# A change to a kernel

A Trainium2 kernel in raw Bass. Each change is traced through the code before it is run; then its result is given, and at the end why.

## The inputs

From the reference program:

~~~python
kernel_name = 'mk_adaln_d1_jaxref_r8_c58ec4'
~~~

The reference program's inputs, by name, type and shape:

~~~text
L0_attn_x: float32 [8, 512, 128]
L0_attn_wq: float32 [1024, 128]
L0_attn_wk: float32 [1024, 128]
L0_attn_wv: float32 [1024, 128]
L0_attn_wo: float32 [128, 1024]
L0_ffn_g_shared: float32 [128]
L0_ffn_W1_s: float32 [2, 128, 512]
L0_ffn_b1_s: float32 [2, 512]
L0_ffn_W2_s: float32 [2, 512, 128]
L0_ffn_b2_s: float32 [2, 128]
L0_ffn_g_routed: float32 [128]
L0_ffn_W1_r: float32 [8, 128, 512]
L0_ffn_b1_r: float32 [8, 512]
L0_ffn_W2_r: float32 [8, 512, 128]
L0_ffn_b2_r: float32 [8, 128]
L0_ffn_centroids: float32 [128, 8]
L0_c: float32 [8, 128]
L0_wmod: float32 [128, 768]
~~~

## The kernel

This version passes the check below. Parts that the changes do not touch are left out, as marked.

~~~python
from contextlib import ExitStack
import concourse.bass as bass
from concourse import mybir
F32 = mybir.dt.float32
F32R = mybir.dt.float32r
ACT = mybir.ActivationFunctionType
ALU = mybir.AluOpType
AX = mybir.AxisListType
ds = bass.ds
P = 128
BATCH, SEQ, C = 8, 512, 128
HEADS, DH = 16, 64
CHUNKS = HEADS
GT = SEQ // HEADS
NPOS = GT * CHUNKS
QUADS = BATCH * SEQ // P
GQ = P // GT
QB = SEQ // P
IT = NPOS // P
KQ = GQ * IT
PAIR = 2
KN = PAIR * KQ
GN = PAIR * GQ
E_S, E_R, HID = 2, 8, 512
E = E_S + E_R
HT = HID // P
EPS_LN = 1e-5
EPS_RMS = float(2.0 ** -23)
NEG = -1.0
TOPK = 2
RING_S, RING_T, RING_P = 2, 2, 4
STEPS = QUADS // PAIR
T_LAG = 3
Q_AT, K_AT, V_AT = (4, 11), (0, 8), 0
Y_AT = 10
RING_G, RING_O = 4, 3
class Count:
    def __init__(self, eng, n):
        self.eng, self.n = eng, n
    def __call__(self, sem, per, count):
        if isinstance(self.n, int):
            if self.n * per + count > 0:
                self.eng.wait_ge(sem, self.n * per + count)
        else:
            self.eng.wait_ge(sem, self.n * per + count)
def chain(eng, sem):
    seen = [0]
    def link(ins):
        seen[0] += 1
        ins.then_inc(sem, 1)
        eng.wait_ge(sem, seen[0])
    return link
def prepare(nc, t, dram):
    with ExitStack() as ctx:
        sem = lambda name: ctx.enter_context(nc.semaphore(name))
        sb = lambda name, shape, dt=F32: ctx.enter_context(nc.sbuf_tensor(name, shape, dt))
# ... lines 57 to 67 left out
        pmod = ctx.enter_context(nc.psum_tensor("pmod", [P, 2, 512], F32))
        pT = ctx.enter_context(nc.psum_tensor("pT", [P, 2, 512], F32))
        pm = ctx.enter_context(nc.psum_tensor("pm", [P, 2, BATCH], F32))
        block = ctx.enter_context(nc.Block())
        @block.sync
        def _(sp):
            sp.dma_start(cT[:], dram["cT"]).then_inc(loaded_c, 16)
            sp.dma_start(wmod[:], dram["wmod"]).then_inc(loaded_c, 16)
            sp.dma_start(t["x"][:], dram["x"].rearrange("(q p) c -> p q c", p=P)).then_inc(loaded_x, 16)
            for name in ("wq", "wk", "wv", "wo"):
                sp.dma_start(t[name][:], dram[name + "T"]).then_inc(loaded_w, 16)
            sp.wait_ge(loaded_w, 4 * 16)
            sp.wait_ge(loaded_x, 16)
        @block.gpsimd
        def _(pool):
            link = chain(pool, pchain)
            link(pool.memset(t["ident"][:], 0.0))
            pool.affine_select(out=t["ident"][:], in_=t["ident"][:], compare_op=ALU.not_equal, fill=1.0,
                               base=0, pattern=[[-1, P]], channel_multiplier=1).then_inc(ident_ready, 1)
            link(pool.memset(t["hT"][:, QUADS:QUADS + 2, :], 0.0))
        @block.scalar
        def _(act):
            act.wait_ge(loaded_c, 32)
            act.activation(ec[:], cT[:], ACT.Exp, scale=NEG).then_inc(exp_c, 1)
            for b in range(BATCH):
                act.wait_ge(modB_done, b + 1)
                act.activation(t["modB"][:, :, b, :], pmod[:, b % 2, :].rearrange("p (k c) -> p k c", c=C),
                               ACT.Copy).then_inc(modB_copied, 1)
            act.wait_ge(var_ready, 1)
            act.activation(t["rstd"][:], t["var"][:], ACT.Sqrt).then_inc(std_ready, 1)
        @block.tensor
        def _(pe):
            pe.wait_ge(silu_ready, 1)
            for k in range(2):
                mm = pe.matmul(pm[:, k, :], wmod[:, k * C:(k + 1) * C], sc[:], start=True, stop=True)
            mm.then_inc(modT_done, 1)
            pe.wait_ge(silu_ready, 2)
            for b in range(BATCH):
                if b >= 2:
                    pe.wait_ge(modB_copied, b - 1)
                pe.matmul(pmod[:, b % 2, :], scB[:, b, :], wmod[:, 2 * C:6 * C], start=True,
                          stop=True).then_inc(modB_done, 1)
            pe.wait_ge(ident_ready, 1)
            for b in range(BATCH):
                pe.wait_ge(z_ready, b + 1)
                if b >= 2:
                    pe.wait_ge(hT_ready, b - 1)
                for q in range(QB):
                    mm = pe.transpose(pT[:, b % 2, q * P:(q + 1) * P], z[:, b % 2, q, :], t["ident"][:])
                mm.then_inc(zT_done, 1)
        @block.vector
        def _(dve):
# ... lines 120 to 127 left out
            layernorm_stats(dve, link, t)
            dve.tensor_scalar(t["var"][:], t["var"][:], EPS_LN, None, ALU.add).then_inc(var_ready, 1)
            dve.wait_ge(modT_done, 1)
            link(dve.tensor_copy(t["saT"][:], pm[:, 0, :]))
# ... lines 132 to 134 left out
            for b in range(BATCH + 1):
                if b < BATCH:
                    if b >= 2:
                        dve.wait_ge(zT_done, b - 1)
                    for q in range(QB):
                        k = b * QB + q
                        ins = dve.tensor_scalar(z[:, b % 2, q, :], t["x"][:, k, :], t["mean"][:, k:k + 1],
                                                t["rstd"][:, k:k + 1], ALU.subtract, ALU.mult)
                    ins.then_inc(z_ready, 1)
                if b >= 1:
                    dve.wait_ge(zT_done, b)
                    dve.tensor_scalar(t["hT"][:, (b - 1) * QB:b * QB, :].rearrange("p q c -> p (q c)"),
                                      pT[:, (b - 1) % 2, :], t["caT"][:, b - 1:b], t["saT"][:, b - 1:b],
                                      ALU.mult, ALU.add).then_inc(hT_ready, 1)
            dve.wait_ge(loaded_w, 4 * 16)
            link(dve.tensor_scalar(t["wq"][:], t["wq"][:], float(DH) ** -0.5, None, ALU.mult))
# ... lines 151 to 162 left out
        ins = dve.bn_stats(st[:, q, :], t["x"][:, q, :])
# ... lines 164 to 173 left out
def attend(nc, t):
    with ExitStack() as ctx:
        sem = lambda name: ctx.enter_context(nc.semaphore(name))
        sb = lambda name, shape, dt=F32: ctx.enter_context(nc.sbuf_tensor(name, shape, dt))
        psum = lambda name, n: ctx.enter_context(nc.psum_tensor(name, [P, n, 512], F32))
        hq_ready, y_done, y_out = sem("hq_ready"), sem("y_done"), sem("y_out")
        q_done, k_done, v_done = sem("q_done"), sem("k_done"), sem("v_done")
        q_hi, k_hi, v_hi, ol_out = sem("q_hi"), sem("k_hi"), sem("v_hi"), sem("ol_out")
        q_lo, k_lo, v_lo = sem("q_lo"), sem("k_lo"), sem("v_lo")
        pv_done, o_out = sem("pv_done"), sem("o_out")
        s_done, max_done, exp_done, rden_done, p_scaled, t_done, t_hi, t_lo = map(
            sem, ("s_done", "max_done", "exp_done", "rden_done", "p_scaled", "t_done", "t_hi", "t_lo"))
        pool_turn, k_copied = sem("pool_turn"), sem("k_copied")
        hq = sb("hq", [P, 2, P])
        Q = sb("Q", [P, 2, GQ, NPOS], F32R)
        KH = sb("KH", [P, 2, GQ, NPOS], F32R)
        KL = sb("KL", [P, 2, GQ, NPOS], F32R)
        V = sb("V", [P, 2, GQ, IT, 2, DH], F32R)
        prob = sb("prob", [P, RING_P, NPOS])
        PH = sb("PH", [P, 2, IT, NPOS], F32R)
        PL = sb("PL", [P, 2, IT, NPOS], F32R)
        OL = sb("OL", [DH, NPOS])
        O = sb("O", [P, CHUNKS // 2, P])
        nmax, den, rden = (sb(name, [P, RING_P]) for name in ("nmax", "den", "rden"))
        ps_s, ps_t, ps_o, ps_q, ps_k, ps_vy = (
            psum("ps_s", RING_S), psum("ps_t", RING_T), psum("ps_o", 1), psum("ps_q", 1), psum("ps_k", 1),
            psum("ps_vy", 1))
        ps_v, ps_y = ps_vy[:, 0, 0:IT * DH], ps_vy[:, 0, IT * DH:IT * DH + C]
        hT, ident = t["hT"], t["ident"]
        def within(n, per, index):
            return not isinstance(n, int) or 0 <= n * per + index < STEPS * per
        def project(pe, n, k):
            cnt, g, kq = Count(pe, n), k // IT, k % KQ
            nxt, slot = 1 - (g // GQ) % 2, g % GQ
            for at, w, bank, low, parts, done in ((Q_AT, t["wq"], ps_q, q_lo, 2, q_done),
                                                  (K_AT, t["wk"], ps_k, k_lo, 2, k_done)):
                if kq not in at:
                    continue
                half = at.index(kq)
                f = 2 * (k // KQ) + half
                cnt(low, parts * 2 * PAIR, parts * (f + 2))
                if half == 0:
                    cnt(hq_ready, PAIR, k // KQ + 2)
                for c in range(4):
                    pair = 4 * half + c
                    mm = pe.matmul(bank[:, 0, c * P:(c + 1) * P], w[:, pair * P:(pair + 1) * P], hq[:, nxt, :],
                                   start=True, stop=True)
                mm.then_inc(done, 1)
            if k % IT == V_AT:
                cnt(v_lo, GN, g + GQ)
                if kq > Y_AT:
                    cnt(y_out, PAIR, k // KQ)
                cnt(hq_ready, PAIR, k // KQ + 2)
                wv = t["wv"][:].rearrange("p (a c d) -> p c a d", c=4, d=DH)
                for c in range(4):
                    mm = pe.matmul(ps_v[c * GT:(c + 1) * GT, :],
                                   hq[:, nxt, slot * GT:(slot + 1) * GT], wv[:, c], start=True, stop=True,
                                   tile_position=(0, c * GT))
                mm.then_inc(v_done, 1)
        def pe_tile(pe, n, k):
            cnt, g, i = Count(pe, n), k // IT, k % IT
            if within(n, KN, k):
                par, slot = (g // GQ) % 2, g % GQ
                if k % KQ == 0:
                    cnt(q_lo, 4 * PAIR, 4 * (k // KQ) + 4)
                    cnt(k_copied, 64 * PAIR, 64 * (k // KQ) + 64)
                cnt(exp_done, KN, k - RING_S + 1)
                for part in (KH, KL):
                    mm = pe.matmul(ps_s[:, k % RING_S, :], Q[:, par, slot, i * P:(i + 1) * P],
                                   part[:, par, slot, :], start=(part is KH), stop=(part is KL))
                mm.then_inc(s_done, 1)
                project(pe, n, k)
            kt = k - T_LAG
            if within(n, KN, kt):
                cnt(p_scaled, KN, kt + 1)
                cnt(t_lo, KN, kt - RING_T + 1)
                for a in range(IT):
                    mm = pe.transpose(ps_t[:, kt % RING_T, a * P:(a + 1) * P],
                                      prob[:, kt % RING_P, a * P:(a + 1) * P], ident[:])
                mm.then_inc(t_done, 1)
            if i in (0, 1):
                gt, a0 = g - 2, 2 * i
                if within(n, GN, gt):
                    if a0 == 0:
                        cnt(t_lo, KN, IT * (gt + 1))
                        cnt(v_lo, GN, gt + 1)
                        cnt(o_out, GN, gt)
                    par, slot = (gt // GQ) % 2, gt % GQ
                    for a in (a0, a0 + 1):
                        for part in (PH, PL):
                            mm = pe.matmul(ps_o[:, 0, :], V[:, par, slot, a].rearrange("p h d -> p (h d)"),
                                           part[:, gt % 2, a, :], start=(a == 0 and part is PH),
                                           stop=(a == IT - 1 and part is PL))
                    if a0:
                        mm.then_inc(pv_done, 1)
            qt = k // KQ - 1
            if k % KQ == Y_AT and within(n, PAIR, qt):
                cnt(o_out, GN, GQ * (qt + 1))
                live = within(n, KN, k)
                cnt(v_lo, GN, g + GQ + 1 if live else GQ)
                for c in range(CHUNKS // 2):
                    mm = pe.matmul(ps_y, O[:, c, :], t["wo"][:, c * C:(c + 1) * C], start=(c == 0),
                                   stop=(c == CHUNKS // 2 - 1))
                mm.then_inc(y_done, 1)
        def by_group(bank, rows):
            return bank[rows, 0, :].rearrange("p (c g t) -> p c g t", c=4, g=GQ)
        def into_groups(buf, rows, par, half, odd):
            v = buf[rows, par, :, :].rearrange("p g (c o t) -> p o c g t", o=2, t=GT)
            return v[:, odd, 4 * half:4 * half + 4]
        HALF = (slice(0, DH), slice(DH, P))
        def act_project(act, n, k):
            cnt, g, kq = Count(act, n), k // IT, k % KQ
            nxt, slot = 1 - (g // GQ) % 2, g % GQ
            if kq in Q_AT:
                half = Q_AT.index(kq)
                cnt(q_done, 2 * PAIR, 2 * (k // KQ) + half + 3)
                for odd in range(2):
                    act.activation(into_groups(Q, HALF[0], nxt, half, odd), by_group(ps_q, HALF[odd]),
                                   ACT.Copy).then_inc(q_hi, 1)
            for odd in range(2):
                if kq - odd in K_AT:
                    half = K_AT.index(kq - odd)
                    cnt(k_done, 2 * PAIR, 2 * (k // KQ) + half + 3)
                    act.activation(into_groups(KH, HALF[0], nxt, half, odd), by_group(ps_k, HALF[odd]),
                                   ACT.Copy).then_inc(k_hi, 1)
            if k % IT == V_AT:
                cnt(v_done, GN, g + GQ + 1)
                cnt(pv_done, GN, g - GQ + 1)
                act.activation(V[:, nxt, slot, :, 0, :], ps_v.rearrange("p (a d) -> p a d", d=DH),
                               ACT.Copy).then_inc(v_hi, 1)
        def act_tile(act, n, k):
            cnt, g, i = Count(act, n), k // IT, k % IT
            if within(n, KN, k):
                cnt(max_done, KN, k + 1)
                cnt(t_done, KN, k - RING_P + 1)
                r = k % RING_P
                act.activation(prob[:, r, :], ps_s[:, k % RING_S, :], ACT.Exp, bias=nmax[:, r:r + 1],
                               accum_out=den[:, r:r + 1]).then_inc(exp_done, 1)
                act_project(act, n, k)
            kt = k - T_LAG
            if within(n, KN, kt):
                gt, it = kt // IT, kt % IT
                cnt(t_done, KN, kt + 1)
                if it == 0:
                    cnt(pv_done, GN, gt - 1)
                act.activation(PH[:, gt % 2, :, it * P:(it + 1) * P],
                               ps_t[:, kt % RING_T, :].rearrange("p (a q) -> p a q", a=IT),
                               ACT.Copy).then_inc(t_hi, 1)
            gt = g - 2
            if i == 2 and within(n, GN, gt):
                cnt(pv_done, GN, gt + 1)
                act.activation(OL[:], ps_o[HALF[1], 0, :], ACT.Copy).then_inc(ol_out, 1)
            qt = k // KQ - 1
            if k % KQ == Y_AT + 1 and within(n, PAIR, qt):
                cnt(y_done, PAIR, qt + 1)
                act.activation(hT[:, ds(n * PAIR + qt, 1), :].rearrange("p q c -> p (q c)"), ps_y,
                               ACT.Copy).then_inc(y_out, 1)
        def dve_project(dve, n, k):
            cnt, g, kq = Count(dve, n), k // IT, k % KQ
            nxt, slot = 1 - (g // GQ) % 2, g % GQ
            for part in (1, 2):
                f = 2 * (k // KQ)
                if kq - part in Q_AT:
                    half, odd = Q_AT.index(kq - part), part - 1
                    cnt(q_hi, 4 * PAIR, 2 * (f + half + 2) + odd + 1)
                    dve.tensor_tensor(into_groups(Q, HALF[1], nxt, half, odd), by_group(ps_q, HALF[odd]),
                                      into_groups(Q, HALF[0], nxt, half, odd), ALU.subtract).then_inc(q_lo, 1)
                if kq - part in K_AT:
                    half, odd, rows = K_AT.index(kq - part), part - 1, HALF[0]
                    cnt(k_hi, 4 * PAIR, 2 * (f + half + 2) + odd + 1)
                    dve.tensor_tensor(into_groups(KL, rows, nxt, half, odd), by_group(ps_k, HALF[odd]),
                                      into_groups(KH, rows, nxt, half, odd), ALU.subtract).then_inc(k_lo, 1)
            if k % IT == V_AT + 1:
                cnt(v_hi, GN, g + GQ + 1)
                dve.tensor_tensor(V[:, nxt, slot, :, 1, :], ps_v.rearrange("p (a d) -> p a d", d=DH),
                                  V[:, nxt, slot, :, 0, :], ALU.subtract).then_inc(v_lo, 1)
        def dve_tile(dve, n, k):
            cnt, g, i = Count(dve, n), k // IT, k % IT
            if within(n, KN, k):
                cnt(s_done, KN, k + 1)
                dve.tensor_reduce(nmax[:, k % RING_P:k % RING_P + 1], ps_s[:, k % RING_S, :], AX.X, ALU.max,
                                  negate=True).then_inc(max_done, 1)
            gt = g - 2
            if i == 3 and within(n, GN, gt):
                slot = gt % GQ
                cnt(ol_out, GN, gt + 1)
                if slot == 0:
                    cnt(y_done, PAIR, gt // GQ)
                for odd in range(2):
                    v = "p (c o t) -> p o c t"
                    ins = dve.tensor_tensor(O[HALF[odd], :, slot * GT:(slot + 1) * GT],
                                            ps_o[HALF[0], 0, :].rearrange(v, o=2, t=GT)[:, odd],
                                            OL[:].rearrange(v, o=2, t=GT)[:, odd], ALU.add)
                ins.then_inc(o_out, 1)
            kt = k - T_LAG - 1
            if within(n, KN, kt):
                gt, it = kt // IT, kt % IT
                cnt(t_hi, KN, kt + 1)
                dve.tensor_tensor(PL[:, gt % 2, :, it * P:(it + 1) * P],
                                  ps_t[:, kt % RING_T, :].rearrange("p (a q) -> p a q", a=IT),
                                  PH[:, gt % 2, :, it * P:(it + 1) * P], ALU.subtract).then_inc(t_lo, 1)
            if within(n, KN, k):
                r = k % RING_P
                cnt(exp_done, KN, k + 1)
                dve.reciprocal(rden[:, r:r + 1], den[:, r:r + 1]).then_inc(rden_done, 1)
                dve_project(dve, n, k)
        def pool_tile(pool, n, k):
            cnt, r = Count(pool, n), k % RING_P
            cnt(rden_done, KN, k + 1)
            pool.sem_inc(pool_turn, 1)
            pool.tensor_scalar(prob[:, r, :], prob[:, r, :], rden[:, r:r + 1], 1.0, ALU.mult,
                               ALU.mult).then_inc(p_scaled, 1)
            if k % KQ == 1:
                quad = k // KQ
                cnt(v_done, GN, GQ * (quad + 1))
                pool.tensor_copy(hq[:, quad, :], hT[:, ds(n * PAIR + quad + 2, 1), :].rearrange("p q c -> p (q c)")
                                 ).then_inc(hq_ready, 1)
        def copy_keys(sp, n, quad):
            cnt, nxt = Count(sp, n), 1 - quad
            for half in range(2):
                for buf, ready in ((KH, k_hi), (KL, k_lo)):
                    cnt(ready, 4 * PAIR, 2 * (2 * quad + half + 3))
                    cols = slice(8 * half * GT, 8 * (half + 1) * GT)
                    sp.dma_start(buf[HALF[1], nxt, :, cols].bitcast(F32), buf[HALF[0], nxt, :, cols].bitcast(F32)).then_inc(k_copied, 16)
        def steps(eng, tile):
            for k in range(KN):
                tile(eng, 0, k)
            with eng.Fori(1, STEPS) as n:
                for k in range(KN):
                    tile(eng, n, k)
        block = ctx.enter_context(nc.Block())
        @block.sync
        def _(sp):
            copy_keys(sp, -1, 1)
            with sp.Fori(0, STEPS) as n:
                for quad in range(PAIR):
                    copy_keys(sp, n, quad)
            sp.wait_ge(k_copied, 64 * (QUADS + 1))
        @block.tensor
        def _(pe):
            for k in range(KQ, KN):
                project(pe, -1, k)
            steps(pe, pe_tile)
            for k in range(Y_AT + 3):
                pe_tile(pe, STEPS, k)
        @block.scalar
        def _(act):
            for k in range(KQ, KN):
                act_project(act, -1, k)
            steps(act, act_tile)
            for k in range(Y_AT + 3):
                act_tile(act, STEPS, k)
        @block.vector
        def _(dve):
            for k in range(KQ, KN):
                dve_project(dve, -1, k)
            steps(dve, dve_tile)
            for k in range(Y_AT + 3):
                dve_tile(dve, STEPS, k)
        @block.gpsimd
        def _(pool):
            for quad in range(2):
                pool.tensor_copy(hq[:, quad, :], hT[:, quad, :]).then_inc(hq_ready, 1)
            steps(pool, pool_tile)
def route(nc, t, dram):
    with ExitStack() as ctx:
        sem = lambda name: ctx.enter_context(nc.semaphore(name))
        sb = lambda name, shape, dt=F32: ctx.enter_context(nc.sbuf_tensor(name, shape, dt))
# ... lines 442 to 455 left out
        p_u = ctx.enter_context(nc.psum_tensor("p_u", [P, 2, 512], F32))
        p_n = ctx.enter_context(nc.psum_tensor("p_n", [P, 2, 512], F32))
        p_l = ctx.enter_context(nc.psum_tensor("p_l", [P, 2, 512], F32))
# ... lines 459 to 461 left out
        def _(sp):
            for name in ("cent", "g2"):
                sp.dma_start(t[name][:], dram[name]).then_inc(w_loaded, 16)
            for e in range(E_S):
                sp.dma_start(t["w1"][:, e, :], dram["w1s"][e]).then_inc(w1_loaded, 16)
                sp.dma_start(t["w2"][:, e, :, :], dram["w2s"][e].rearrange("(h p) c -> p h c", p=P)).then_inc(w_loaded, 16)
            for e in range(E_R):
                sp.dma_start(t["w1"][:, E_S + e, :], dram["w1r"][e]).then_inc(w1_loaded, 16)
                sp.dma_start(t["w2"][:, E_S + e, :, :], dram["w2r"][e].rearrange("(h p) c -> p h c", p=P)).then_inc(w_loaded, 16)
            sp.dma_start(t["b1"][:, 0:E_S * HT], dram["b1s"]).then_inc(w_loaded, 16)
            sp.dma_start(t["b1"][:, E_S * HT:], dram["b1r"]).then_inc(w_loaded, 16)
            sp.dma_start(t["b2"][0:E_S, :], dram["b2s"]).then_inc(w_loaded, 16)
            sp.dma_start(t["b2"][E_S:E, :], dram["b2r"]).then_inc(w_loaded, 16)
            sp.wait_ge(w_loaded, 16 * (6 + E))
        @block.gpsimd
        def _(pool):
            link = chain(pool, pchain)
            link(pool.memset(lower[:], 1.0))
            pool.affine_select(out=lower[:], in_=lower[:], compare_op=ALU.is_gt, fill=0.0, base=0,
                               pattern=[[1, E_R], [-1, E_R]], channel_multiplier=0).then_inc(lower_ready, 1)
        @block.scalar
        def _(act):
            act.wait_ge(var_ready, 1)
            act.activation(t["rstd"][:], t["var"][:], ACT.Sqrt).then_inc(std_ready, 1)
            for k in range(QUADS):
                if k % QB == 0:
                    act.wait_ge(u_ready, k // QB + 1)
                if k >= 2:
                    act.wait_ge(ms_ready, k - 1)
                act.activation(sq[:, k % 2, :], t["u"][:, k, :], ACT.Square, accum_out=ms[:, k:k + 1]).then_inc(ms_ready, 1)
            act.wait_ge(mse_ready, 1)
            act.activation(rr[:], rr[:], ACT.Sqrt).then_inc(rms_ready, 1)
            for b in range(BATCH + 1):
                if b < BATCH:
                    act.wait_ge(tr_done, b + 1)
                    if b >= 2:
                        act.wait_ge(logit_done, b - 1)
                    act.activation(uT[:, b % 2, :], p_u[:, b % 2, :], ACT.Copy).then_inc(uT_ready, 1)
                if b >= 1:
                    act.wait_ge(logit_done, b)
                    act.activation(logit[:, (b - 1) * QB:b * QB, :],
                                   p_l[:, (b - 1) % 2, 0:QB * E_R].rearrange("p (q e) -> p q e", e=E_R),
                                   ACT.Copy).then_inc(logit_ready, 1)
            act.wait_ge(logit_ready, BATCH)
            act.activation(logit[:], logit[:], ACT.Exp, scale=NEG).then_inc(expl, 1)
        @block.tensor
        def _(pe):
            pe.wait_ge(w_loaded, 16 * (6 + E))
            for b in range(BATCH + 1):
                if b < BATCH:
                    pe.wait_ge(un_ready, b + 1)
                    if b >= 2:
                        pe.wait_ge(uT_ready, b - 1)
                        pe.wait_ge(unT_ready, b - 1)
                    for q in range(QB):
                        pe.transpose(p_u[:, b % 2, q * P:(q + 1) * P], t["u"][:, b * QB + q, :], t["ident"][:])
                        mm = pe.transpose(p_n[:, b % 2, q * P:(q + 1) * P], un[:, b % 2, q, :], t["ident"][:])
                    mm.then_inc(tr_done, 1)
                if b >= 1:
                    pe.wait_ge(uT_ready, b)
                    if b >= 3:
                        pe.wait_ge(logit_ready, b - 2)
                    for q in range(QB):
                        mm = pe.matmul(p_l[:, (b - 1) % 2, q * E_R:(q + 1) * E_R], uT[:, (b - 1) % 2, q * P:(q + 1) * P],
                                       t["cent"][:], start=True, stop=True)
                    mm.then_inc(logit_done, 1)
        @block.vector
        def _(dve):
            link = chain(dve, dchain)
            def spread(k, b):
                return t["modB"][:, k, b, :].unsqueeze(1).to_broadcast([P, QB, C])
# ... lines 533 to 540 left out
            layernorm_stats(dve, link, t)
            dve.tensor_scalar(t["var"][:], t["var"][:], EPS_LN, None, ALU.add).then_inc(var_ready, 1)
            dve.wait_ge(std_ready, 1)
            link(dve.reciprocal(t["rstd"][:], t["rstd"][:]))
            for b in range(BATCH):
# ... lines 546 to 550 left out
                link(dve.tensor_tensor(t["u"][:, sl, :], z[:, b % 2, :, :], spread(2, b), ALU.mult))
                dve.tensor_tensor(t["u"][:, sl, :], t["u"][:, sl, :], spread(1, b), ALU.add).then_inc(u_ready, 1)
            dve.wait_ge(ms_ready, QUADS)
            dve.tensor_scalar(rr[:], ms[:], 1.0 / C, EPS_RMS, ALU.mult, ALU.add).then_inc(mse_ready, 1)
            dve.wait_ge(rms_ready, 1)
            link(dve.reciprocal(rr[:], rr[:]))
            for b in range(BATCH + 1):
                if b < BATCH:
                    if b >= 2:
                        dve.wait_ge(tr_done, b - 1)
                    for k in range(b * QB, (b + 1) * QB):
                        ins = dve.tensor_scalar(un[:, b % 2, k % QB, :], t["u"][:, k, :], rr[:, k:k + 1], None, ALU.mult)
                    ins.then_inc(un_ready, 1)
                if b >= 1:
                    dve.wait_ge(tr_done, b)
# ... lines 566 to 591 left out
def mix(nc, t, dram):
    with ExitStack() as ctx:
        sem = lambda name: ctx.enter_context(nc.semaphore(name))
        sb = lambda name, shape, dt=F32: ctx.enter_context(nc.sbuf_tensor(name, shape, dt))
# ... lines 596 to 598 left out
        G = sb("G", [P, RING_G, 512])
# ... lines 600 to 603 left out
        p_h = ctx.enter_context(nc.psum_tensor("p_h", [P, RING_G, 512], F32))
        p_o = ctx.enter_context(nc.psum_tensor("p_o", [P, RING_O, 512], F32))
        p_g = ctx.enter_context(nc.psum_tensor("p_g", [P, 512], F32))
        block = ctx.enter_context(nc.Block())
        units = [(e, h) for e in range(E) for h in range(HT)]
        U = len(units)
        SUMS = 1 + E_R
# ... lines 611 to 613 left out
        def _(pool):
            with pool.Fori(0, BATCH) as b:
                pool.wait_ge(gT_done, b + 1)
                pool.tensor_copy(gq[:], t["gate"][:, ds(b * QB, QB), :]).then_inc(gq_ready, 1)
        @block.tensor
        def _(pe):
            pe.sem_inc(w2_done, RING_G)
            pe.sem_inc(gT_done, 1)
            with pe.Fori(0, BATCH) as b:
                pe.wait_ge(gq_ready, b + 1)
                for q in range(QB):
                    mm = pe.transpose(p_g[0:E, q * P:(q + 1) * P], gq[:, q, :], t["ident"][:])
                mm.then_inc(gT_done, 1)
                def second(u):
                    e, h = units[u]
                    s = sum_of(e)
                    first = h == 0 and e in (0, *range(E_S, E))
                    if first:
                        pe.wait_ge(out_taken, b * SUMS + s + 1)
                    if u == 0:
                        pe.wait_ge(gT_ready, b + 1)
                        for q in range(QB):
                            pe.matmul(p_o[:, s % RING_O, q * P:(q + 1) * P], gT[:, q, :], t["b2"][:], start=(q == 0),
                                      stop=False, skip_group_check=True)
                    pe.wait_ge(g_ready, b * U + u + 1)
                    for q in range(QB):
                        mm = pe.matmul(p_o[:, s % RING_O, q * P:(q + 1) * P], G[:, u % RING_G, q * P:(q + 1) * P],
                                       t["w2"][:, e, h, :], start=(first and q == 0 and u > 0), stop=closes(u),
                                       skip_group_check=True)
                    mm.then_inc(w2_done, 1)
                for u in range(U + 1):
                    if u < U:
                        e, h = units[u]
                        pe.matmul(p_h[:, u % RING_G, :], t["w1"][:, e, h * P:(h + 1) * P],
                                  t["unT"][:, ds(b * 512, 512)], start=True, stop=True).then_inc(h_done, 1)
                    if u >= 1:
                        second(u - 1)
        @block.scalar
        def _(act):
            with act.Fori(0, BATCH) as b:
                for u in range(U):
                    act.wait_ge(w2_done, b * U + u + 1)
                    act.wait_ge(h_done, b * U + u + 1)
                    act.activation(G[:, u % RING_G, :], p_h[:, u % RING_G, :], ACT.Gelu,
                                   bias=t["b1"][:, u:u + 1]).then_inc(g_ready, 1)
        @block.vector
        def _(dve):
            dve.sem_inc(out_taken, RING_O)
            with dve.Fori(0, BATCH) as b:
                dve.wait_ge(gT_done, b + 2)
                dve.tensor_copy(gT[:].rearrange("e q p -> e (q p)"), p_g[0:E, :]).then_inc(gT_ready, 1)
                for s in range(SUMS):
                    last = (E_S + s) * HT
                    if s:
                        dve.wait_ge(acc_ready, b * SUMS + s)
                    dve.wait_ge(w2_done, b * U + last + RING_G)
                    bank = p_o[:, s % RING_O, :].rearrange("p (q c) -> p q c", c=C)
                    if s == 0:
                        ins = dve.tensor_tensor(acc[:], bank, t["u"][:, ds(b * QB, QB), :], ALU.add)
                    else:
                        for q in range(QB):
                            gate = t["gate"][:].rearrange("p q e -> p (q e)")[:, ds(b * (QB * E) + q * E + E_S + s - 1, 1)]
                            ins = dve.scalar_tensor_tensor(out=acc[:, q, :], in0=bank[:, q, :], scalar=gate,
                                                           in1=acc[:, q, :], op0=ALU.mult, op1=ALU.add)
                    ins.then_inc(acc_ready, 1)
                    dve.wait_ge(acc_ready, b * SUMS + s + 1)
                    dve.sem_inc(out_taken, 1)
                dve.wait_ge(stored, b * 16 + 16)
                dve.tensor_tensor(res[:], acc[:], t["modB"][:, 3, ds(b, 1), :].to_broadcast([P, QB, C]),
                                  ALU.mult).then_inc(res_ready, 1)
                dve.wait_ge(res_ready, b * 2 + 1)
                dve.tensor_tensor(res[:], res[:], t["x"][:, ds(b * QB, QB), :], ALU.add).then_inc(res_ready, 1)
        @block.sync
        def _(sp):
            sp.sem_inc(stored, 16)
            out = dram["out"].rearrange("(b q p) c -> b p q c", q=QB, p=P)
            with sp.Fori(0, BATCH) as b:
                sp.wait_ge(res_ready, b * 2 + 2)
                sp.dma_start(out[ds(b, 1)].rearrange("b p q c -> (b p) q c"), res[:]).then_inc(stored, 16)
            sp.wait_ge(stored, 16 * (BATCH + 1))
def program(nc, dram):
    with ExitStack() as ctx:
        t = {}
        def keep(name, shape, dt=F32):
            t[name] = ctx.enter_context(nc.sbuf_tensor("t_" + name, shape, dt))
# ... lines 699 to 707 left out
        with ExitStack() as first:
            for name in ("wq", "wk", "wv", "wo"):
                t[name] = first.enter_context(nc.sbuf_tensor("t_" + name, [P, CHUNKS * DH], F32))
# ... lines 711 to 723 left out
def kernel(L0_attn_x, L0_attn_wq, L0_attn_wk, L0_attn_wv, L0_attn_wo, L0_ffn_g_shared, L0_ffn_W1_s, L0_ffn_b1_s,
# ... lines 725 to 742 left out
    dram = {k[:-5]: nc.dram_tensor(k, v.shape, F32, kind="ExternalInput").ap() for k, v in arrays.items()}
    dram["out"] = nc.dram_tensor("out_dram", (BATCH * SEQ, C), F32, kind="ExternalOutput").ap()
# ... lines 745 to 748 left out
~~~

## The check

Each version is built for the chip and then run in the instruction-level simulator with its race detector on. The run must end, and the outputs must be finite and agree with the reference within bounds. A version can fail by a data race, a semaphore race, a deadlock, NaN or inf, wrong values, a read of memory that it has not written, or a refusal by the build. The simulator fills memory that was never written with NaN and refuses most reads of bytes that still belong to an earlier tile.

## Change 1, to the kernel above

~~~diff
--- before.py
+++ after.py
@@ -31,8 +31,10 @@
 RING_S, RING_T, RING_P = 2, 2, 4
 STEPS = QUADS // PAIR
 T_LAG = 3
-Q_AT, K_AT, V_AT = (4, 11), (0, 8), 0
-Y_AT = 10
+QK_AT, V_AT = (0, 4, 8, 12), (2, 5, 9, 11)
+Y_AT = (13, 15)
+PV_LAG = 10
+FN, PN = 4 * PAIR, GN // 2
 RING_G, RING_O = 4, 3
 class Count:
     def __init__(self, eng, n):
@@ -177,53 +179,48 @@
         sb = lambda name, shape, dt=F32: ctx.enter_context(nc.sbuf_tensor(name, shape, dt))
         psum = lambda name, n: ctx.enter_context(nc.psum_tensor(name, [P, n, 512], F32))
         hq_ready, y_done, y_out = sem("hq_ready"), sem("y_done"), sem("y_out")
-        q_done, k_done, v_done = sem("q_done"), sem("k_done"), sem("v_done")
-        q_hi, k_hi, v_hi, ol_out = sem("q_hi"), sem("k_hi"), sem("v_hi"), sem("ol_out")
-        q_lo, k_lo, v_lo = sem("q_lo"), sem("k_lo"), sem("v_lo")
-        pv_done, o_out = sem("pv_done"), sem("o_out")
-        s_done, max_done, exp_done, rden_done, p_scaled, t_done, t_hi, t_lo = map(
-            sem, ("s_done", "max_done", "exp_done", "rden_done", "p_scaled", "t_done", "t_hi", "t_lo"))
-        pool_turn, k_copied = sem("pool_turn"), sem("k_copied")
+        qk_done, part_hi, part_lo, k_copied = sem("qk_done"), sem("part_hi"), sem("part_lo"), sem("k_copied")
+        v_done, v_ready = sem("v_done"), sem("v_ready")
+        pv_done, o_dve, o_act = sem("pv_done"), sem("o_dve"), sem("o_act")
+        s_done, max_done, exp_done, rden_done, p_scaled, t_done, t_out = map(
+            sem, ("s_done", "max_done", "exp_done", "rden_done", "p_scaled", "t_done", "t_out"))
+        pool_turn = sem("pool_turn")
         hq = sb("hq", [P, 2, P])
         Q = sb("Q", [P, 2, GQ, NPOS], F32R)
         KH = sb("KH", [P, 2, GQ, NPOS], F32R)
         KL = sb("KL", [P, 2, GQ, NPOS], F32R)
-        V = sb("V", [P, 2, GQ, IT, 2, DH], F32R)
+        V = sb("V", [P, 2, GQ, IT, DH])
         prob = sb("prob", [P, RING_P, NPOS])
-        PH = sb("PH", [P, 2, IT, NPOS], F32R)
-        PL = sb("PL", [P, 2, IT, NPOS], F32R)
-        OL = sb("OL", [DH, NPOS])
+        PT = sb("PT", [P, GQ, IT, NPOS])
         O = sb("O", [P, CHUNKS // 2, P])
         nmax, den, rden = (sb(name, [P, RING_P]) for name in ("nmax", "den", "rden"))
-        ps_s, ps_t, ps_o, ps_q, ps_k, ps_vy = (
-            psum("ps_s", RING_S), psum("ps_t", RING_T), psum("ps_o", 1), psum("ps_q", 1), psum("ps_k", 1),
-            psum("ps_vy", 1))
+        ps_s, ps_t, ps_o, ps_qk, ps_vy = (
+            psum("ps_s", RING_S), psum("ps_t", RING_T), psum("ps_o", 2), psum("ps_qk", 1), psum("ps_vy", 1))
         ps_v, ps_y = ps_vy[:, 0, 0:IT * DH], ps_vy[:, 0, IT * DH:IT * DH + C]
         hT, ident = t["hT"], t["ident"]
+        HALF = (slice(0, DH), slice(DH, P))
         def within(n, per, index):
             return not isinstance(n, int) or 0 <= n * per + index < STEPS * per
+        def fill_of(k):
+            return 4 * (k // KQ + 1) + QK_AT.index(k % KQ)
         def project(pe, n, k):
-            cnt, g, kq = Count(pe, n), k // IT, k % KQ
-            nxt, slot = 1 - (g // GQ) % 2, g % GQ
-            for at, w, bank, low, parts, done in ((Q_AT, t["wq"], ps_q, q_lo, 2, q_done),
-                                                  (K_AT, t["wk"], ps_k, k_lo, 2, k_done)):
-                if kq not in at:
-                    continue
-                half = at.index(kq)
-                f = 2 * (k // KQ) + half
-                cnt(low, parts * 2 * PAIR, parts * (f + 2))
-                if half == 0:
-                    cnt(hq_ready, PAIR, k // KQ + 2)
+            cnt, quad, kq = Count(pe, n), k // KQ, k % KQ
+            nxt = 1 - quad
+            if kq in QK_AT:
+                f = QK_AT.index(kq)
+                w, half = (t["wk"], t["wq"])[f % 2], f // 2
+                cnt(part_lo, FN * 2, 2 * fill_of(k))
+                if f == 0:
+                    cnt(hq_ready, PAIR, quad + 2)
                 for c in range(4):
                     pair = 4 * half + c
-                    mm = pe.matmul(bank[:, 0, c * P:(c + 1) * P], w[:, pair * P:(pair + 1) * P], hq[:, nxt, :],
+                    mm = pe.matmul(ps_qk[:, 0, c * P:(c + 1) * P], w[:, pair * P:(pair + 1) * P], hq[:, nxt, :],
                                    start=True, stop=True)
-                mm.then_inc(done, 1)
-            if k % IT == V_AT:
-                cnt(v_lo, GN, g + GQ)
-                if kq > Y_AT:
-                    cnt(y_out, PAIR, k // KQ)
-                cnt(hq_ready, PAIR, k // KQ + 2)
+                mm.then_inc(qk_done, 1)
+            if kq in V_AT:
+                slot = V_AT.index(kq)
+                cnt(v_ready, GN, GQ * (quad + 1) + slot)
+                cnt(y_out, PAIR, quad - 1)
                 wv = t["wv"][:].rearrange("p (a c d) -> p c a d", c=4, d=DH)
                 for c in range(4):
                     mm = pe.matmul(ps_v[c * GT:(c + 1) * GT, :],
@@ -231,12 +228,12 @@
                                    tile_position=(0, c * GT))
                 mm.then_inc(v_done, 1)
         def pe_tile(pe, n, k):
-            cnt, g, i = Count(pe, n), k // IT, k % IT
+            cnt, kq = Count(pe, n), k % KQ
             if within(n, KN, k):
-                par, slot = (g // GQ) % 2, g % GQ
-                if k % KQ == 0:
-                    cnt(q_lo, 4 * PAIR, 4 * (k // KQ) + 4)
-                    cnt(k_copied, 64 * PAIR, 64 * (k // KQ) + 64)
+                par, slot, i = (k // KQ) % 2, kq // IT, k % IT
+                if kq == 0:
+                    cnt(part_lo, FN * 2, 8 * (k // KQ + 1))
+                    cnt(k_copied, 64 * PAIR, 64 * (k // KQ + 1))
                 cnt(exp_done, KN, k - RING_S + 1)
                 for part in (KH, KL):
                     mm = pe.matmul(ps_s[:, k % RING_S, :], Q[:, par, slot, i * P:(i + 1) * P],
@@ -246,63 +243,65 @@
             kt = k - T_LAG
             if within(n, KN, kt):
                 cnt(p_scaled, KN, kt + 1)
-                cnt(t_lo, KN, kt - RING_T + 1)
+                cnt(t_out, KN, kt - RING_T + 1)
                 for a in range(IT):
                     mm = pe.transpose(ps_t[:, kt % RING_T, a * P:(a + 1) * P],
                                       prob[:, kt % RING_P, a * P:(a + 1) * P], ident[:])
                 mm.then_inc(t_done, 1)
-            if i in (0, 1):
-                gt, a0 = g - 2, 2 * i
-                if within(n, GN, gt):
-                    if a0 == 0:
-                        cnt(t_lo, KN, IT * (gt + 1))
-                        cnt(v_lo, GN, gt + 1)
-                        cnt(o_out, GN, gt)
-                    par, slot = (gt // GQ) % 2, gt % GQ
-                    for a in (a0, a0 + 1):
-                        for part in (PH, PL):
-                            mm = pe.matmul(ps_o[:, 0, :], V[:, par, slot, a].rearrange("p h d -> p (h d)"),
-                                           part[:, gt % 2, a, :], start=(a == 0 and part is PH),
-                                           stop=(a == IT - 1 and part is PL))
-                    if a0:
-                        mm.then_inc(pv_done, 1)
+            p, j = (k - PV_LAG) // 8, (k - PV_LAG) % 8
+            if within(n, PN, p):
+                half, a = j // IT, j % IT
+                cols = slice(half * 256, half * 256 + 256)
+                if a == 0:
+                    cnt(t_out, KN, 8 * p + IT + 2 * (half + 1))
+                if j == 0:
+                    cnt(v_ready, GN, 2 * (p + 1))
+                    cnt(o_dve, 2 * PN, 2 * (p - 1))
+                    cnt(o_act, 2 * PN, 2 * (p - 1))
+                for m in range(2):
+                    g = 2 * p + m
+                    mm = pe.matmul(ps_o[HALF[m], p % 2, cols], V[:, (g // GQ) % 2, g % GQ, a, :],
+                                   PT[:, g % GQ, a, cols], start=(j == 0), stop=(a == IT - 1),
+                                   tile_position=(0, m * DH), skip_group_check=True)
+                if j == 7:
+                    mm.then_inc(pv_done, 1)
             qt = k // KQ - 1
-            if k % KQ == Y_AT and within(n, PAIR, qt):
-                cnt(o_out, GN, GQ * (qt + 1))
-                live = within(n, KN, k)
-                cnt(v_lo, GN, g + GQ + 1 if live else GQ)
-                for c in range(CHUNKS // 2):
+            if kq in Y_AT and within(n, PAIR, qt):
+                if kq == Y_AT[0]:
+                    cnt(o_dve, 2 * PN, 4 * (qt + 1))
+                    cnt(o_act, 2 * PN, 4 * (qt + 1))
+                    cnt(v_ready, GN, GQ * (qt + (3 if within(n, KN, k) else 2)))
+                y_part = Y_AT.index(kq)
+                for c in range(4 * y_part, 4 * y_part + 4):
                     mm = pe.matmul(ps_y, O[:, c, :], t["wo"][:, c * C:(c + 1) * C], start=(c == 0),
-                                   stop=(c == CHUNKS // 2 - 1))
-                mm.then_inc(y_done, 1)
-        def by_group(bank, rows):
-            return bank[rows, 0, :].rearrange("p (c g t) -> p c g t", c=4, g=GQ)
+                                   stop=(c == CHUNKS // 2 - 1), skip_group_check=True)
+                if y_part:
+                    mm.then_inc(y_done, 1)
+        def by_group(rows):
+            return ps_qk[rows, 0, :].rearrange("p (c g t) -> p c g t", c=4, g=GQ)
         def into_groups(buf, rows, par, half, odd):
             v = buf[rows, par, :, :].rearrange("p g (c o t) -> p o c g t", o=2, t=GT)
             return v[:, odd, 4 * half:4 * half + 4]
-        HALF = (slice(0, DH), slice(DH, P))
+        def o_half(m, p, odd):
+            slot = (2 * p + m) % GQ
+            return (O[HALF[odd], :, slot * GT:(slot + 1) * GT],
+                    ps_o[HALF[m], p % 2, :].rearrange("p (c o t) -> p o c t", o=2, t=GT)[:, odd])
+        def before_o(cnt, p, m):
+            if m == 0:
+                cnt(pv_done, PN, p + 1)
+                if p % 2 == 0:
+                    cnt(y_done, PAIR, p // 2)
         def act_project(act, n, k):
-            cnt, g, kq = Count(act, n), k // IT, k % KQ
-            nxt, slot = 1 - (g // GQ) % 2, g % GQ
-            if kq in Q_AT:
-                half = Q_AT.index(kq)
-                cnt(q_done, 2 * PAIR, 2 * (k // KQ) + half + 3)
-                for odd in range(2):
-                    act.activation(into_groups(Q, HALF[0], nxt, half, odd), by_group(ps_q, HALF[odd]),
-                                   ACT.Copy).then_inc(q_hi, 1)
+            cnt = Count(act, n)
             for odd in range(2):
-                if kq - odd in K_AT:
-                    half = K_AT.index(kq - odd)
-                    cnt(k_done, 2 * PAIR, 2 * (k // KQ) + half + 3)
-                    act.activation(into_groups(KH, HALF[0], nxt, half, odd), by_group(ps_k, HALF[odd]),
-                                   ACT.Copy).then_inc(k_hi, 1)
-            if k % IT == V_AT:
-                cnt(v_done, GN, g + GQ + 1)
-                cnt(pv_done, GN, g - GQ + 1)
-                act.activation(V[:, nxt, slot, :, 0, :], ps_v.rearrange("p (a d) -> p a d", d=DH),
-                               ACT.Copy).then_inc(v_hi, 1)
+                if (k - odd) % KQ in QK_AT:
+                    ks = k - odd
+                    f = QK_AT.index(ks % KQ)
+                    cnt(qk_done, FN, fill_of(ks) + 1)
+                    act.activation(into_groups((KH, Q)[f % 2], HALF[0], 1 - ks // KQ, f // 2, odd),
+                                   by_group(HALF[odd]), ACT.Copy).then_inc(part_hi, 1)
         def act_tile(act, n, k):
-            cnt, g, i = Count(act, n), k // IT, k % IT
+            cnt = Count(act, n)
             if within(n, KN, k):
                 cnt(max_done, KN, k + 1)
                 cnt(t_done, KN, k - RING_P + 1)
@@ -315,65 +314,50 @@
                 gt, it = kt // IT, kt % IT
                 cnt(t_done, KN, kt + 1)
                 if it == 0:
-                    cnt(pv_done, GN, gt - 1)
-                act.activation(PH[:, gt % 2, :, it * P:(it + 1) * P],
+                    cnt(pv_done, PN, gt // 2 - 1)
+                act.activation(PT[:, gt % GQ, :, it * P:(it + 1) * P],
                                ps_t[:, kt % RING_T, :].rearrange("p (a q) -> p a q", a=IT),
-                               ACT.Copy).then_inc(t_hi, 1)
-            gt = g - 2
-            if i == 2 and within(n, GN, gt):
-                cnt(pv_done, GN, gt + 1)
-                act.activation(OL[:], ps_o[HALF[1], 0, :], ACT.Copy).then_inc(ol_out, 1)
-            qt = k // KQ - 1
-            if k % KQ == Y_AT + 1 and within(n, PAIR, qt):
+                               ACT.Copy).then_inc(t_out, 1)
+            p, m = (k - PV_LAG) // 8 - 1, (k - PV_LAG) % 8
+            if m < 2 and within(n, PN, p):
+                before_o(cnt, p, m)
+                o, sums = o_half(m, p, 1)
+                act.activation(o, sums, ACT.Copy).then_inc(o_act, 1)
+            qt = k // KQ - 2
+            if k % KQ == 0 and within(n, PAIR, qt):
                 cnt(y_done, PAIR, qt + 1)
                 act.activation(hT[:, ds(n * PAIR + qt, 1), :].rearrange("p q c -> p (q c)"), ps_y,
                                ACT.Copy).then_inc(y_out, 1)
         def dve_project(dve, n, k):
-            cnt, g, kq = Count(dve, n), k // IT, k % KQ
-            nxt, slot = 1 - (g // GQ) % 2, g % GQ
-            for part in (1, 2):
-                f = 2 * (k // KQ)
-                if kq - part in Q_AT:
-                    half, odd = Q_AT.index(kq - part), part - 1
-                    cnt(q_hi, 4 * PAIR, 2 * (f + half + 2) + odd + 1)
-                    dve.tensor_tensor(into_groups(Q, HALF[1], nxt, half, odd), by_group(ps_q, HALF[odd]),
-                                      into_groups(Q, HALF[0], nxt, half, odd), ALU.subtract).then_inc(q_lo, 1)
-                if kq - part in K_AT:
-                    half, odd, rows = K_AT.index(kq - part), part - 1, HALF[0]
-                    cnt(k_hi, 4 * PAIR, 2 * (f + half + 2) + odd + 1)
-                    dve.tensor_tensor(into_groups(KL, rows, nxt, half, odd), by_group(ps_k, HALF[odd]),
-                                      into_groups(KH, rows, nxt, half, odd), ALU.subtract).then_inc(k_lo, 1)
-            if k % IT == V_AT + 1:
-                cnt(v_hi, GN, g + GQ + 1)
-                dve.tensor_tensor(V[:, nxt, slot, :, 1, :], ps_v.rearrange("p (a d) -> p a d", d=DH),
-                                  V[:, nxt, slot, :, 0, :], ALU.subtract).then_inc(v_lo, 1)
+            cnt, quad, kq = Count(dve, n), k // KQ, k % KQ
+            for late in (1, 2):
+                if (k - late) % KQ in QK_AT:
+                    ks, odd = k - late, late - 1
+                    f = QK_AT.index(ks % KQ)
+                    par, half = 1 - ks // KQ, f // 2
+                    cnt(part_hi, 2 * FN, 2 * fill_of(ks) + odd + 1)
+                    hi, lo = ((KH, KL), (Q, Q))[f % 2]
+                    dve.tensor_tensor(into_groups(lo, HALF[f % 2], par, half, odd), by_group(HALF[odd]),
+                                      into_groups(hi, HALF[0], par, half, odd), ALU.subtract).then_inc(part_lo, 1)
+            if kq in V_AT:
+                slot = V_AT.index(kq)
+                cnt(v_done, GN, GQ * (quad + 1) + slot + 1)
+                cnt(pv_done, PN, 2 * (quad - 1) + slot // 2 + 1)
+                dve.tensor_copy(V[:, 1 - quad, slot, :, :], ps_v.rearrange("p (a d) -> p a d", d=DH)
+                                ).then_inc(v_ready, 1)
         def dve_tile(dve, n, k):
-            cnt, g, i = Count(dve, n), k // IT, k % IT
+            cnt = Count(dve, n)
+            r = k % RING_P
             if within(n, KN, k):
                 cnt(s_done, KN, k + 1)
-                dve.tensor_reduce(nmax[:, k % RING_P:k % RING_P + 1], ps_s[:, k % RING_S, :], AX.X, ALU.max,
+                dve.tensor_reduce(nmax[:, r:r + 1], ps_s[:, k % RING_S, :], AX.X, ALU.max,
                                   negate=True).then_inc(max_done, 1)
-            gt = g - 2
-            if i == 3 and within(n, GN, gt):
-                slot = gt % GQ
-                cnt(ol_out, GN, gt + 1)
-                if slot == 0:
-                    cnt(y_done, PAIR, gt // GQ)
-                for odd in range(2):
-                    v = "p (c o t) -> p o c t"
-                    ins = dve.tensor_tensor(O[HALF[odd], :, slot * GT:(slot + 1) * GT],
-                                            ps_o[HALF[0], 0, :].rearrange(v, o=2, t=GT)[:, odd],
-                                            OL[:].rearrange(v, o=2, t=GT)[:, odd], ALU.add)
-                ins.then_inc(o_out, 1)
-            kt = k - T_LAG - 1
-            if within(n, KN, kt):
-                gt, it = kt // IT, kt % IT
-                cnt(t_hi, KN, kt + 1)
-                dve.tensor_tensor(PL[:, gt % 2, :, it * P:(it + 1) * P],
-                                  ps_t[:, kt % RING_T, :].rearrange("p (a q) -> p a q", a=IT),
-                                  PH[:, gt % 2, :, it * P:(it + 1) * P], ALU.subtract).then_inc(t_lo, 1)
+            p, m = (k - PV_LAG) // 8 - 1, (k - PV_LAG) % 8
+            if m < 2 and within(n, PN, p):
+                before_o(cnt, p, m)
+                o, sums = o_half(m, p, 0)
+                dve.tensor_copy(o, sums).then_inc(o_dve, 1)
             if within(n, KN, k):
-                r = k % RING_P
                 cnt(exp_done, KN, k + 1)
                 dve.reciprocal(rden[:, r:r + 1], den[:, r:r + 1]).then_inc(rden_done, 1)
                 dve_project(dve, n, k)
@@ -385,16 +369,17 @@
                                ALU.mult).then_inc(p_scaled, 1)
             if k % KQ == 1:
                 quad = k // KQ
-                cnt(v_done, GN, GQ * (quad + 1))
+                cnt(qk_done, FN, 4 * (quad + 1))
                 pool.tensor_copy(hq[:, quad, :], hT[:, ds(n * PAIR + quad + 2, 1), :].rearrange("p q c -> p (q c)")
                                  ).then_inc(hq_ready, 1)
         def copy_keys(sp, n, quad):
             cnt, nxt = Count(sp, n), 1 - quad
             for half in range(2):
-                for buf, ready in ((KH, k_hi), (KL, k_lo)):
-                    cnt(ready, 4 * PAIR, 2 * (2 * quad + half + 3))
+                for buf, ready in ((KH, part_hi), (KL, part_lo)):
+                    cnt(ready, 2 * FN, 2 * (4 * (quad + 1) + 2 * half + 1))
                     cols = slice(8 * half * GT, 8 * (half + 1) * GT)
-                    sp.dma_start(buf[HALF[1], nxt, :, cols].bitcast(F32), buf[HALF[0], nxt, :, cols].bitcast(F32)).then_inc(k_copied, 16)
+                    sp.dma_start(buf[HALF[1], nxt, :, cols].bitcast(F32),
+                                 buf[HALF[0], nxt, :, cols].bitcast(F32)).then_inc(k_copied, 16)
         def steps(eng, tile):
             for k in range(KN):
                 tile(eng, 0, k)
@@ -414,21 +399,21 @@
             for k in range(KQ, KN):
                 project(pe, -1, k)
             steps(pe, pe_tile)
-            for k in range(Y_AT + 3):
+            for k in range(KQ + 1):
                 pe_tile(pe, STEPS, k)
         @block.scalar
         def _(act):
             for k in range(KQ, KN):
                 act_project(act, -1, k)
             steps(act, act_tile)
-            for k in range(Y_AT + 3):
+            for k in range(KQ + 1):
                 act_tile(act, STEPS, k)
         @block.vector
         def _(dve):
             for k in range(KQ, KN):
                 dve_project(dve, -1, k)
             steps(dve, dve_tile)
-            for k in range(Y_AT + 3):
+            for k in range(KQ + 1):
                 dve_tile(dve, STEPS, k)
         @block.gpsimd
         def _(pool):
~~~

### Trace

1. Hunks in order.
- Constants: `QK_AT=(0,4,8,12)`, `V_AT=(2,5,9,11)`, `Y_AT=(13,15)`, `PV_LAG=10`, FN=8, PN=4. KQ=16, KN=32 and GN=8 are unchanged.
- Allocation: semaphores merged (`qk_done`, `part_hi`, `part_lo`, `v_ready`, `o_dve`, `o_act`, `t_out`). V becomes fp32, `PT` replaces PH/PL/OL, `ps_o` has 2 banks, `ps_qk` is shared.
- `project`: four fills of `ps_qk`; V matmuls wait on `v_ready` and `y_out`.
- `pe_tile`: new score waits; PV by pairs of groups into `ps_o[HALF[m], p % 2, cols]`; y split over kq 13 and 15.
- `o_half`, `before_o`, `act_project`, `act_tile`: PT copy, odd=1 copy into O, y copy at kq 0.
- `dve_project`, `dve_tile`: low parts, V copy, odd=0 copy into O.
- `pool_tile` waits on `qk_done`; `copy_keys` waits on `part_hi`/`part_lo`.
- Epilogues run k=0..16.

2. The deciding lines are all in `attend`, which is printed whole; kernel, layernorm_stats, mix, prepare, program and route are partly left out and are not guessed at.

3. Space and operands. PSUM takes 2+2+2+1+1 = 8 banks. `PT` is 4·4·512·4 B = 32 KiB, equal to PH+PL; V halves and OL goes. The PV output is 64 partitions by 256 fp32, starting at partition 0 or 64 and matching `tile_position=(0, m * DH)`. GpSimd has no PSUM operand.

4. `ps_qk`. With n=-1, k=16, `fill_of` is 8 and the offset is -8, so the prologue holds fills 0..3. Can a fill overwrite unread data? Fill F waits `part_lo >= 2F`. Both subtracts of fill F-1 waited on `part_hi`, so ACT's reads are covered as well. ACT reads `HALF[1]` at kq+1 while DVE reads `HALF[0]`: different quadrants. DVE reads `HALF[1]` only after `part_hi >= 2F+2`. No conflict remains here.

5. Scores and keys. At n=0, k=0 the waits are `part_lo >= 8` and `k_copied >= 64`. `copy_keys(-1, 1)` waits for -16+18=2 and -16+22=6, the K fills f=0 and f=2. Could the next quad's DMAs fill the count of 64? They need `part_hi >= 10`, from fill 4, which PE issues after that wait. The last quad's low parts come at kq 13 and 14, before the next kq 0.

6. `hq`. The removed wait was on `v_done`; Pool now waits `qk_done >= 4*(quad+1)`, 4 at n=0. The last V matmul reading that parity is at kq 11 and the last fill at kq 12. The Trainium skill, "PSUM — Partial Sum Buffer", states that matmuls start and complete in program order, so the increment covers the V reads.

7. PV matmuls. Pair p runs at k=8p+10..8p+17. Half 0 needs tiles up to 8p+5 and waits `t_out >= 8p+6`; half 1 needs 8p+7 and waits 8p+8. ACT copies those tiles at k=8p+8 and 8p+10. `start=(j == 0)` fires once for each m, in separate quadrants, and clears the bank's bits there; columns 256..511 at j=4 therefore overwrite and then accumulate. Bank reuse waits `o_dve`, `o_act >= 2(p-1)`, the copies of pair p-2. At n=1, k=0,1 give p=-2, j=6,7, global pair 2, continuing from k=26..31. In the epilogue p=-1 is pair 63 and p=0 is out of range.

8. `PT` and `V` reuse. Group gt=4 waits `pv_done >= 1` at k=19; pair 0 ends at k=17. The V copy for global quad Q waits `pv_done >= 2(Q-1)+slot//2+1`. For slot 2 at kq 9 that increment comes at the end of PE's own step kq 9. Is there a cycle? That PE step needs `exp_done` of tile 7, `v_ready` from kq 5 and `p_scaled` of tile 6, and the DVE work behind each is earlier in DVE's queue. None forms.

9. Bank `ps_vy`. V matmuls of quad Q wait `y_out >= Q-1`, ACT's copy at kq 0. The y matmuls at kq 13 wait `v_ready >= 4(Q+2)`, reached at kq 11. In the epilogue this is 128+4=132, the total count. No V matmul lies between kq 13 and 15, so the y group keeps its bits. In the epilogue y for quad 31 waits `o_act >= 128` (k=11), behind the k=0 copy in ACT's FIFO. The copy at k=16 takes the last y.

10. `O`. y for quad qt waits `o_dve`, `o_act >= 4(qt+1)`, from copies at kq 10 and 11. Even p waits `y_done >= p//2`, raised at k=8p+15 for the copy at k=8p+18. For p=0, m=0 both engines write columns 0..31, DVE in partitions 0-63 and ACT in 64-127, so the writes are disjoint.

11. Reads of `ps_o`. Removed with the old block: `cnt(ol_out, GN, gt + 1)`, which held DVE's read until ACT's read had finished. Now both engines compute `p, m = (k - PV_LAG) // 8 - 1, (k - PV_LAG) % 8`. At n=0, k=18 this gives p=0, m=0. DVE runs `o_half(m, p, 0)` and ACT `o_half(m, p, 1)`. Both sources are `ps_o[HALF[m], p % 2, :]`: bank 0, partitions 0-63, alternate 32-column runs. `odd` selects columns, not partitions.

12. Does anything order those two reads? `before_o` gives both the same wait, `pv_done >= 1`. DVE's step 18 is: max (`max_done`), copy (`o_dve`), wait on `exp_done`. ACT's step 18 is: exp after `max_done >= 19`, PT copy after `t_done >= 16`, O copy. `max_done` is raised before DVE's copy. `t_done >= 16` comes from PE's step 18, whose waits are `exp_done >= 17`, `v_ready >= 8` (kq 11), `y_out`, `p_scaled >= 16` and `t_out >= 14`; none follows DVE's copy. PE's wait on `o_dve` at k=18 is for 2(1-1)=0 and is dropped. DVE never waits on `o_act`, and ACT never on `o_dve`. The same page of the Trainium skill states that ScalarE and VectorE on one bank and quadrant at once collide, reads against reads and at disjoint columns included. The pair recurs at k=19 (partitions 64-127), at k=26, 27 in bank 1, and through the epilogue's k=10, 11.

13. Weighing. The semaphore counts, ring reuse, accumulation bits and space close in steps 3 to 10, with no deadlock or stale read found. The one open fault is the unordered pair of reads of `ps_o` by DVE and ACT in one bank and the same quadrants. The missing order holds on every schedule and is first met at n=0, k=18. The doubt left is whether the detector reports a read against a read; if it does not, the values would be right. The forecast is a data race, as a PSUM bank conflict on `ps_o`.

Verdict before the run: it fails with a data race (chance of passing: 20 in 100).

### Result

The version failed with a data race.

~~~text
PsumBankConflict: PSUM bank conflict (core 0): Activation READ(ps_o) and the earlier DVE READ(ps_o) both use PSUM bank 4, partitions 0-31, and nothing orders them: the earlier instruction is DVE instruction #162 and engine Activation is only synchronized with DVE instructions through #161.
Prior Instruction I-2198 : DVE TensorCopy wait:S[pv_done]>=1 out=[dt.float32@O_set:[[1024, 64], [128, 8], [1, 32]]] in=[dt.float32@ps_o_set:[[1024, 64], [64, 8], [1, 32]]]  update:S[o_dve]++1
Current Instruction I-1627 : ACT Activation wait:S[pv_done]>=1 out=[dt.float32@O_set+65536:[[1024, 64], [128, 8], [1, 32]]] in=[dt.float32@ps_o_set+32:[[1024, 64], [64, 8], [1, 32]], 0, 1, 0] func=ActivationFunctionType.Copy  update:S[o_act]++1
~~~

## Trying a fix

Steps 11 and 12 found this. DVE #162 (I-2198) and Activation I-1627 read bank 4, partitions 0-31, after the same `pv_done>=1`; Activation knows DVE only through #161. Repair: give each engine one partition half, which needs no new wait and cures m=1 and later pairs too.

~~~diff
--- before.py
+++ after.py
@@ -322,5 +322,5 @@
             if m < 2 and within(n, PN, p):
                 before_o(cnt, p, m)
-                o, sums = o_half(m, p, 1)
+                o, sums = o_half(1, p, m)
                 act.activation(o, sums, ACT.Copy).then_inc(o_act, 1)
             qt = k // KQ - 2
@@ -356,5 +356,5 @@
             if m < 2 and within(n, PN, p):
                 before_o(cnt, p, m)
-                o, sums = o_half(m, p, 0)
+                o, sums = o_half(0, p, m)
                 dve.tensor_copy(o, sums).then_inc(o_dve, 1)
             if within(n, KN, k):
~~~

DVE now reads only partitions 0-63 of `ps_o` and ACT only 64-127, so they never share a quadrant. DVE writes slot `2p % GQ` of `O` and ACT the next slot, each in both partition halves, so the writes stay disjoint. Each engine still gives two increments per pair, so the waits of PE hold unchanged. `ps_qk` and `ps_vy` show no similar pair. What remains is a second fault hidden behind the first; a pass is likely. Chance of passing: 88 in 100.

The patched version passed the check.

The run confirms that the two reads of `ps_o` no longer meet in one quadrant, and no second fault showed. It covers the simulator's schedule and detector, and the patched version was not run on a chip. The patch cures the fault with no added wait, so both engines may still copy at the same time and all four copies of a pair remain. The name `m` now picks `odd` in those calls.

## Why change 1 failed

The rule is in the Trainium skill, "PSUM — Partial Sum Buffer": two engines may not access one bank and quadrant at once, reads included; different quadrants are safe.

In the original kernel ACT read `HALF[1]` and DVE `HALF[0]`, and `cnt(ol_out, GN, gt + 1)` ordered them too.

On a chip, reads that overlap in time would give `PSUM_COLLISION`, status 1004, and wrong data for the readers.

The trace in hindsight. Steps 11 and 12 decided it and hold, apart from one detail of step 12 given below. The trace's "bank 0" is slot 0 of `ps_o`, which is PSUM bank 4 after the banks of `ps_s` and `ps_t`.

One detail in step 12 is off: it lists `y_out` among the waits of PE's step 18, but at n=0 that count is 1-1=0 and the wait is dropped. This does not touch the conclusion.

The doubt in step 13 is settled: the detector reports a read against a read. The patched version keeps the waits checked in steps 4 to 10 and passes, which is a simulator result only.

To carry over. When a change splits the evacuation of one PSUM bank between ScalarE and VectorE, check which index selects partitions and which selects columns. A split by columns needs the two reads ordered, by a direct wait or through a chain of waits; a split by 32-partition quadrants does not.
